# A change to a kernel

A Trainium2 kernel in raw Bass. Each change is traced through the code before it is run; then its result is given, and at the end why.

## The inputs

From the reference program:

~~~python
kernel_name = 'mk_macaron_d1_jaxref_r8_b28879'
_drawn_inputs = setup_inputs
def setup_inputs(seed: int=0):
    np.random.seed(seed)
    _w = jnp.asarray
    def _L0_attn_setup():
        import jax, jax.numpy as jnp
        import numpy as np
        D_MODEL = 256
        D_HEAD = 128
        N_HEADS = 16
        D_LATENT = 64
        B = 2
        S = 256
        key = jax.random.key(seed)
        ks = jax.random.split(key, 6)
        sc = 0.02
        return {'x': jax.random.normal(ks[0], (B, S, D_MODEL), jnp.float32), 'W_down': jax.random.normal(ks[1], (D_LATENT, D_MODEL), jnp.float32) * sc, 'W_uk': jax.random.normal(ks[2], (N_HEADS * D_HEAD, D_LATENT), jnp.float32) * sc, 'W_uv': jax.random.normal(ks[3], (N_HEADS * D_HEAD, D_LATENT), jnp.float32) * sc, 'W_q': jax.random.normal(ks[4], (N_HEADS * D_HEAD, D_MODEL), jnp.float32) * sc, 'W_o': jax.random.normal(ks[5], (D_MODEL, N_HEADS * D_HEAD), jnp.float32) * sc}
    _L0_attn_in = _L0_attn_setup()
    def _L0_ffn_setup():
        import jax, jax.numpy as jnp
        import numpy as np
        import math
        NUM_EXPERTS = 12
        TOP_K = 2
        CAP_FACTOR = 1.25
        key = jax.random.key(seed)
        k0, k1, k2, k3, k4 = jax.random.split(key, 5)
        B, S, H, F = (4, 512, 256, 32)
        hidden_states = jax.random.normal(k0, (B, S, H), jnp.float32)
        gate_w = jax.random.normal(k1, (NUM_EXPERTS, H), jnp.float32) * 0.02
        w1 = jax.random.normal(k2, (NUM_EXPERTS, F, H), jnp.float32) * 0.02
        w2 = jax.random.normal(k3, (NUM_EXPERTS, H, F), jnp.float32) * 0.02
        w3 = jax.random.normal(k4, (NUM_EXPERTS, F, H), jnp.float32) * 0.02
        return dict(hidden_states=hidden_states, gate_w=gate_w, w1=w1, w2=w2, w3=w3)
    _L0_ffn_in = _L0_ffn_setup()
    _d = {'L0_attn_x': _L0_attn_in['x'], 'L0_attn_W_down': _L0_attn_in['W_down'], 'L0_attn_W_uk': _L0_attn_in['W_uk'], 'L0_attn_W_uv': _L0_attn_in['W_uv'], 'L0_attn_W_q': _L0_attn_in['W_q'], 'L0_attn_W_o': _L0_attn_in['W_o'], 'L0_ffn_gate_w': _L0_ffn_in['gate_w'], 'L0_ffn_w1': _L0_ffn_in['w1'], 'L0_ffn_w2': _L0_ffn_in['w2'], 'L0_ffn_w3': _L0_ffn_in['w3']}
    _x0 = _d['L0_attn_x']
    _d['L0_attn_x'] = jax.random.normal(jax.random.fold_in(jax.random.key(seed), 1), (2, 512, 256), dtype=_x0.dtype)
    del _x0
    return _d
def setup_inputs(seed=0):
    import zlib
    import numpy as np
    out = dict(_drawn_inputs(seed))
    spreads = {}
    factors = {'L0_attn_W_down': 7.206,
     'L0_attn_W_uk': 8.0,
     'L0_attn_W_uv': 6.324,
     'L0_attn_W_q': 8.0,
     'L0_attn_W_o': 6.436,
     'L0_ffn_gate_w': 8.0,
     'L0_ffn_w1': 8.0,
     'L0_ffn_w2': 8.0,
     'L0_ffn_w3': 8.0}
    for name, (base, spread) in spreads.items():
        noise = np.random.default_rng([zlib.crc32(name.encode()), seed]).standard_normal(out[name].shape)
        drawn = base * np.exp(spread * noise) if base else spread * noise
        out[name] = jnp.asarray(drawn.astype(out[name].dtype))
    for name, factor in factors.items():
        out[name] = (out[name] * factor).astype(out[name].dtype)
    return out
~~~

## The kernel

This version passes the check below. Parts that the changes do not touch are left out, as marked.

~~~python
import concourse.bass as bass
from concourse import mybir
from contextlib import ExitStack
def bass_macaron_moe_mla_moe(
    nc: bass.Bass,
    x_in: bass.AP,
    W_down: bass.AP,
    W_uk: bass.AP,
    W_uv: bass.AP,
    W_q: bass.AP,
    W_o: bass.AP,
    gate_w: bass.AP,
    w1: bass.AP,
    w2: bass.AP,
    w3: bass.AP,
    out: bass.AP,
):
    F32 = mybir.dt.float32
    BF16 = mybir.dt.bfloat16
    FP16 = mybir.dt.float16
    I32 = mybir.dt.int32
    ALU = mybir.AluOpType
    ACT = mybir.ActivationFunctionType
    AX = mybir.AxisListType
    P = 128
    B, SEQ, D = x_in.shape
    T = B * SEQ
    NB = T // P
    SB = SEQ // P
    DC = D // P
    HALF = T // 2
    HB = HALF // P
    E, F, _ = w1.shape
    EF = E * F
    FC = EF // P
    EPC = P // F
    CAP = -(-T * 5 // (E * 4))
    LAT = W_down.shape[0]
    H = W_uk.shape[0] // P
    NP = H // 2
    SCALE = 1.0 / float(P) ** 0.5
    EPS = 1e-5
    HUGE = 1.5e38
    HEAD_UNITS = [[(0, 2, 0), (0, 0, 3 * P)], [(0, 3, 0)], [(0, 1, 0), (1, 1, 2 * P)],
                  [(1, 2, 0), (1, 0, 3 * P)], [(1, 3, 0)]]
    HU = len(HEAD_UNITS)
    UNITS = 2 * HU
    LAST_UNIT = [2, 4]
    SCORE_BANK = [0, 1, 7, 2, 0, 1, 2, 0, 1, 7]
    HELD_BY = [-3, -2, -1, -4, 0, 1, 3, 4, 5, None]
    OUT_BANK = [2, 0, 1, 7, 3, 2, 5, 4]
    x_d = x_in.rearrange("b s d -> (b s) d").rearrange("(n p) d -> p n d", p=P)
    out_d = out.rearrange("b s d -> (b s) d").rearrange("(n p) d -> p n d", p=P)
    ctx = ExitStack()
    with ctx:
        def sb(name, shape, dt):
            return ctx.enter_context(nc.sbuf_tensor(name, shape, dt))
        def sem(name):
            return ctx.enter_context(nc.semaphore(name))
        ident = sb("ident", [P, P], F32)
# ... lines 61 to 67 left out
        X = sb("X", [P, NB, D], F32)
# ... lines 69 to 121 left out
        uc = wqo[:, :, :].rearrange("p a n -> p (a n)").bitcast(BF16).rearrange("p (h t) -> p h t", h=H)
        woT_buf = sb("woT_buf", [P, 2, H * D], BF16)
        woT = [woT_buf[:, part, :].rearrange("p (h d) -> p h d", h=H) for part in range(2)]
        c_hi = woT_buf[:, :, :].rearrange("p a n -> p (a n)").rearrange("p (i n c) -> p i n c", i=NP, n=NB)
        wuv_hl = [sb("wuv_hi", [P, H, LAT], BF16), sb("wuv_lo", [P, H, LAT], BF16)]
        c_lo = ffn_buf[:, :, :].rearrange("p a n -> p (a n)").bitcast(BF16).rearrange("p (i n c) -> p i n c", i=NP, n=NB)
# ... lines 128 to 130 left out
        latT_lo = sb("latT_lo", [P, T], BF16)
        lat = sb("lat", [P, NB, 2 * LAT + 1], BF16)
        stage = sb("stage", [P, 2, T], BF16)
        prob = sb("prob", [P, 2, SEQ], F32)
        pT_hi = sb("pT_hi", [P, 2, SEQ], FP16)
        pT_lo = sb("pT_lo", [P, 2, SEQ], FP16)
        nmax = sb("nmax", [P, UNITS, 2], F32)
        rsum = sb("rsum", [P, B, SB], F32)
        craw = sb("craw", [P, B, SB, LAT], F32)
        cst = sb("cst", [P, B, SB, LAT], F32)
        bank = [ctx.enter_context(nc.psum_tensor(f"bank{i}", [P, 512], F32)) for i in range(8)]
# ... lines 142 to 186 left out
        n_lo = sem("n_lo")
# ... lines 188 to 190 left out
        u_ps = sem("u_ps")
        u_hi = sem("u_hi")
        u_lo = sem("u_lo")
        u_moved = [sem(f"u_moved{t}") for t in range(2)]
        s_ps = sem("s_ps")
        max_ready = sem("max_ready")
        prob_ready = sem("prob_ready")
        pT_ps = sem("pT_ps")
        pThi_ready = sem("pThi_ready")
        pTlo_ready = sem("pTlo_ready")
        ctx_ps = sem("ctx_ps")
        rsum_ready = sem("rsum_ready")
        ctx_free = sem("ctx_free")
        cst_ready = sem("cst_ready")
        chi_ready = sem("chi_ready")
        clo_ready = sem("clo_ready")
        chi_last = sem("chi_last")
        clo_last = sem("clo_last")
        cT_early = sem("cT_early")
        cT_mid = sem("cT_mid")
# ... lines 211 to 223 left out
        N_W = 2 * DC + 3
        GATE_AT = D + DC * LAT
        def tokens(t):
            return slice(t * HALF, (t + 1) * HALF)
        def blk(n):
            return slice(n * P, (n + 1) * P)
        def beyond(i, j):
            return isinstance(i, int) and i * UNITS + j >= NP * UNITS
        @block.sync
        def _(sp):
            sp.dma_start(X[:, 0:HB // 2, :], x_d[:, 0:HB // 2, :]).then_inc(ld["x0"], 16)
            sp.dma_start(w3n[:, :, :], w3.rearrange("e f d -> (e f) d").rearrange("(j p) d -> p j d", p=P)).then_inc(ld["w3"], 16)
            sp.dma_start(gaten[:, :], gate_w).then_inc(ld["gate"], 16)
            for c in range(DC):
                sp.dma_start(w2n[:, c, :].rearrange("p (e f) -> p e f", e=E),
                             w2[:, blk(c), :].rearrange("e p f -> p e f")).then_inc(ld["w2"], 16)
            sp.dma_start(wdn[:, :], W_down).then_inc(ld["wd"], 16)
            sp.dma_start(wq, W_q.rearrange("(h p) d -> p h d", p=P)).then_inc(ld["wq"], 16)
            sp.dma_start(wuk[:, :, :], W_uk.rearrange("(h p) l -> p h l", p=P)).then_inc(ld["wuk"], 16)
            sp.dma_start(wo, W_o.rearrange("(c p) n -> p c n", p=P)).then_inc(ld["wo"], 16)
            sp.dma_start(wuv[:, :, :], W_uv.rearrange("(h p) l -> p h l", p=P)).then_inc(ld["wuv"], 16)
            sp.wait_ge(woT_hi, 8)
            def transpose_context(i, first, until, done):
                for part, c in enumerate((c_hi, c_lo)):
                    sp.dma_start_transpose(cT[:, i, part, first:until, :],
                                           c[:, i, first:until, :].rearrange("p n c -> p (n c)")).then_inc(done, 16)
            for i in range(NP):
                for t in range(2):
                    sp.wait_ge(u_lo, i * 2 + (t + 1))
                    for side in range(2):
                        for part in range(2):
                            sp.dma_start(uc[LAT * part:LAT * (part + 1), i * 2 + side:i * 2 + side + 1, tokens(t)],
                                         stage[LAT * side:LAT * (side + 1), part:part + 1, tokens(t)]).then_inc(u_moved[t], 16)
                if i >= 2:
                    sp.wait_ge(clo_ready, B + 2 * B * (i - 1))
                    transpose_context(i - 2, 0, NB, cT_early)
            sp.wait_ge(clo_ready, B + 2 * B * (NP - 1))
            transpose_context(NP - 2, 0, NB, cT_mid)
            for b in range(B):
                sp.wait_ge(clo_ready, B + 2 * B * (NP - 1) + b + 1)
                sp.wait_ge(clo_last, b + 1)
                transpose_context(NP - 1, SB * b, SB * (b + 1), cT_last[b])
            for n in range(NB):
                sp.wait_ge(x_added[2], n + 1)
                sp.dma_start(out_d[:, n, :], X[:, n, :]).then_inc(stored, 16)
            sp.wait_ge(stored, 16 * NB)
        @block.gpsimd
        def _(pool):
            nc.gpsimd.memset(onesb[:, :], 1.0).then_inc(ones_ready, 1)
            nc.gpsimd.memset(ident[:, :], 0.0)
            nc.gpsimd.memset(tri[:, :], 1.0)
# ... lines 275 to 296 left out
            def ffn(L):
                for c in range(DC):
                    pool.wait_ge(xT_32[L], c + 1)
                    nc.gpsimd.tensor_tensor(xT_lo[:, c, tokens(0)], xT[:, c, :], xT_hi[:, c, tokens(0)],
                                            ALU.subtract).then_inc(xTlo_ready[2 * L], 1)
                if L == 0:
                    pool.wait_ge(w_lo, N_W + 1)
                    nc.gpsimd.tensor_copy(gate_parts[:, :, 0, :], gateT[:, :, :]).then_inc(gate_step, 1)
                    pool.wait_ge(gate_step, 1)
                    nc.gpsimd.tensor_tensor(gate_rest[:, :, :], gateT[:, :, :], gate_parts[:, :, 0, :], ALU.subtract).then_inc(gate_step, 1)
                    pool.wait_ge(gate_step, 2)
                    nc.gpsimd.tensor_copy(gate_parts[:, :, 1, :], gate_rest[:, :, :]).then_inc(gate_step, 1)
                    pool.wait_ge(gate_step, 3)
                    nc.gpsimd.tensor_tensor(gate_parts[:, :, 2, :], gate_rest[:, :, :], gate_parts[:, :, 1, :], ALU.subtract).then_inc(gate_step, 1)
                for s in (0, 1, 3):
                    t, j = divmod(s, FC)
                    pool.wait_ge(hThi_ready[L], s + 1)
                    nc.gpsimd.tensor_tensor(hT_lo[:, j, tokens(t)], g[:, j, tokens(t)], hT_hi[:, j, tokens(t)],
                                            ALU.subtract).then_inc(hTlo_pool[L], 1)
            ffn(0)
            pool.wait_ge(ld["wuv"], 16)
            nc.gpsimd.tensor_copy(wuv_hl[0][:, :, :], wuv[:, :, :]).then_inc(wuv_hi, 1)
            pool.wait_ge(wuv_hi, 1)
            nc.gpsimd.tensor_tensor(wuv_hl[1][:, :, :], wuv[:, :, :], wuv_hl[0][:, :, :], ALU.subtract).then_inc(wuv_lo, 1)
            pool.wait_ge(n_hi, 4)
            def divide_context(i, side):
                for b in range(B):
                    of_head = slice(LAT * side, LAT * (side + 1))
                    pool.wait_ge(rsum_ready, i * (2 * B) + (side * B + b + 1))
                    pool.wait_ge(ctx_free, i * (2 * B) + (side * B + B + b + 1))
                    nc.gpsimd.tensor_tensor(cst[:, b, :, :], craw[:, b, :, :],
                                            rsum[:, b, :].unsqueeze(2).to_broadcast([P, SB, LAT]), ALU.mult).then_inc(cst_ready, 1)
                    pool.wait_ge(cst_ready, i * (2 * B) + (side * B + b + 1))
                    hi, lo = (c[:, bass.ds(i, 1), SB * b:SB * (b + 1), of_head].rearrange("p i n l -> p (i n) l") for c in (c_hi, c_lo))
                    nc.gpsimd.tensor_copy(hi, cst[:, b, :, :]).then_inc(chi_ready, 1)
                    pool.wait_ge(chi_ready, i * (2 * B) + (side * B + b + 1))
                    nc.gpsimd.tensor_tensor(lo, cst[:, b, :, :], hi, ALU.subtract).then_inc(clo_ready, 1)
            with pool.Fori(0, NP - 1) as i:
                for side in range(2):
                    divide_context(i, side)
            divide_context(NP - 1, 0)
            ffn(1)
        @block.scalar
        def _(act):
            act.dma_start(X[:, HB // 2:HB, :], x_d[:, HB // 2:HB, :]).then_inc(ld["x0"], 16)
            act.dma_start(w1n[:, :, :], w1.rearrange("e f d -> (e f) d").rearrange("(j p) d -> p j d", p=P)).then_inc(ld["w1"], 16)
            act.dma_start(X[:, HB:NB, :], x_d[:, HB:NB, :]).then_inc(ld["x1"], 16)
            def layernorm_std(i, t):
                act.wait_ge(var_ready[i], t + 1)
                half = slice(t * HB, (t + 1) * HB)
                nc.scalar.activation(std[:, half], ve[:, half], ACT.Sqrt).then_inc(std_ready[i], 1)
# ... lines 348 to 354 left out
            def ffn(L):
                def copy_h1(s):
                    act.wait_ge(h_ps[L], s + 1)
                    if s >= 2:
                        act.wait_ge(z_ready[L], s - 1)
                    nc.scalar.copy(h1c[:, s % 2, :], bank[2 * (s % 2)][:, :]).then_inc(h1_ready[L], 1)
                def silu(s):
                    t, j = divmod(s, FC)
                    act.wait_ge(z_ready[L], s + 1)
                    nc.scalar.activation(g[:, j, tokens(t)], g[:, j, tokens(t)], ACT.Silu).then_inc(silu_ready[L], 1)
                def split_h(s):
                    t, j = divmod(s, FC)
                    act.wait_ge(hw_ready[L], s + 1)
                    nc.scalar.copy(hT_hi[:, j, tokens(t)], g[:, j, tokens(t)]).then_inc(hThi_ready[L], 1)
                copy_h1(0)
                split_xT(L, 1)
                copy_h1(1)
                silu(0)
                silu(1)
                act.wait_ge(dlt_ready[L], 1)
                nc.scalar.activation(share[:, 0, :], dlt[:, :], ACT.Tanh, scale=-0.5)
                nc.scalar.activation(share[:, 1, :], dlt[:, :], ACT.Tanh, scale=0.5).then_inc(share_ready[L], 1)
                copy_h1(2)
                copy_h1(3)
                silu(2)
                silu(3)
                split_h(0)
                split_h(1)
                copy_h1(4)
                silu(4)
                split_h(2)
                copy_h1(5)
                silu(5)
                for s in range(3, 2 * FC):
                    split_h(s)
# ... lines 390 to 405 left out
            for k in range(2 * DC):
                t, c = divmod(k, DC)
                act.wait_ge(xT_ps[1], k + 1)
                nc.scalar.copy(xT_hi[:, c, tokens(t)], bank[k][:, :]).then_inc(xThi_ready[1], 1)
            def split_woT(k):
                act.wait_ge(woT_ps, k + 1)
                nc.scalar.copy(woT[0][:, 2 * k:2 * k + 2, :].rearrange("p h d -> p (h d)"), bank[4 + k % 3][:, :]).then_inc(woT_hi, 1)
            def split_N(k):
                act.wait_ge(n_ps, k + 1)
                nc.scalar.copy(Nv[0][:, 2 * k:2 * k + 2, :].rearrange("p h d -> p (h d)"), bank[3 + k][:, :]).then_inc(n_hi, 1)
            def split_queries(i, t):
                if not isinstance(i, int):
                    act.wait_ge(u_moved[t], i * 64)
                act.wait_ge(u_ps, i * 2 + (t + 1))
                nc.scalar.copy(stage[:, 0, tokens(t)], bank[7][:, :]).then_inc(u_hi, 1)
            def exponent(i, j):
                u = j % UNITS
                act.wait_ge(max_ready, i * UNITS + (j + 1))
                for n, (b, q, at) in enumerate(HEAD_UNITS[u % HU]):
                    cols = slice(at, at + P * (q + 1))
                    last = nc.scalar.activation(prob[:, u % 2, cols], bank[SCORE_BANK[u]][:, cols], ACT.Exp,
                                                bias=nmax[:, u, n:n + 1])
                last.then_inc(prob_ready, 1)
            def split(i, j):
                act.wait_ge(pT_ps, i * UNITS + (j + 1))
                nc.scalar.copy(pT_hi[:, j % 2, :], bank[3 + j % 2][:, :]).then_inc(pThi_ready, 1)
            def attention_step(i, j, queries=True):
                if not beyond(i, j + 3):
                    exponent(i, j + 3)
                if queries and j in (1, 3):
                    split_queries(i + 1, j // 2)
                if not beyond(i, j + 2):
                    split(i, j + 2)
            for k in range(3):
                split_woT(k)
# ... lines 441 to 443 left out
            for t in range(2):
                act.wait_ge(lat_ps, t + 1)
                nc.scalar.copy(latT_hi[:, tokens(t)], bank[t][:, :]).then_inc(lat_hi, 1)
            split_queries(0, 1)
            act.wait_ge(lat_ps, 3)
            nc.scalar.copy(lat[:, :, 0:LAT], bank[2][:, :].rearrange("p (n l) -> p n l", n=NB)).then_inc(lat_hi, 1)
            for k in range(4):
                split_N(k)
            exponent(0, 0)
            exponent(0, 1)
            split(0, 0)
            exponent(0, 2)
            split(0, 1)
            attention_step(0, 0)
            with act.Fori(0, NP - 1) as i:
                for j in range(1, UNITS + 1):
                    attention_step(i, j)
            for j in range(1, UNITS - 2):
                attention_step(NP - 1, j, queries=False)
            def split_last_context(b):
                act.wait_ge(ctx_free, (H - 1) * B + B + b + 1)
                nc.scalar.copy(c_hi[:, NP - 1, SB * b:SB * (b + 1), LAT:2 * LAT], cst[:, b, :, :]).then_inc(chi_last, 1)
            split_last_context(0)
            split_last_context(1)
# ... lines 468 to 472 left out
        def _(dve):
# ... lines 474 to 512 left out
            def over_experts(v):
                return v.unsqueeze(2).to_broadcast([P, NB, E])
# ... lines 515 to 613 left out
            def split_woT(k):
                dve.wait_ge(woT_hi, k + 1)
                hi, lo = (w[:, 2 * k:2 * k + 2, :].rearrange("p h d -> p (h d)") for w in woT)
                nc.vector.tensor_tensor(lo, bank[4 + k % 3][:, :], hi, ALU.subtract).then_inc(woT_lo, 1)
            def split_N(k):
                dve.wait_ge(n_hi, k + 1)
                hi, lo = (m[:, 2 * k:2 * k + 2, :].rearrange("p h d -> p (h d)") for m in Nv)
                nc.vector.tensor_tensor(lo, bank[3 + k][:, :], hi, ALU.subtract).then_inc(n_lo, 1)
            def split_queries(i, t):
                dve.wait_ge(u_hi, i * 2 + (t + 1))
                nc.vector.tensor_tensor(stage[:, 1, tokens(t)], bank[7][:, :], stage[:, 0, tokens(t)],
                                        ALU.subtract).then_inc(u_lo, 1)
            def row_max(i, j):
                u = j % UNITS
                dve.wait_ge(s_ps, i * UNITS + (j + 1))
                parts = HEAD_UNITS[u % HU]
                src = bank[SCORE_BANK[u]]
                if len({q for _, q, _ in parts}) == 1:
                    last = nc.vector.tensor_reduce(nmax[:, u, 0:len(parts)], src[:, :].rearrange("p (a n) -> p a n", a=len(parts)),
                                                   AX.X, ALU.max, negate=True)
                else:
                    for n, (b, q, at) in enumerate(parts):
                        last = nc.vector.tensor_reduce(nmax[:, u, n:n + 1], src[:, at:at + P * (q + 1)], AX.X, ALU.max, negate=True)
                last.then_inc(max_ready, 1)
            def split(i, j):
                dve.wait_ge(pThi_ready, i * UNITS + (j + 1))
                nc.vector.tensor_tensor(pT_lo[:, j % 2, :], bank[3 + j % 2][:, :], pT_hi[:, j % 2, :],
                                        ALU.subtract).then_inc(pTlo_ready, 1)
            def take_context(i, side, b):
                src = bank[5 + b][:, 0:SB * (LAT + 1)].rearrange("p (q l) -> p q l", q=SB)
                dve.wait_ge(clo_ready, i * (2 * B) + (side * B + 1 + b))
                dve.wait_ge(ctx_ps, i * (2 * B) + (side * B + b + 1))
                nc.vector.reciprocal(rsum[:, b, :], src[:, :, LAT]).then_inc(rsum_ready, 1)
                nc.vector.tensor_copy(craw[:, b, :, :], src[:, :, 0:LAT]).then_inc(ctx_free, 1)
            def normalise_last(b):
                src = bank[5 + b][:, 0:SB * (LAT + 1)].rearrange("p (q l) -> p q l", q=SB)
                dve.wait_ge(clo_ready, (H - 1) * B + 1 + b)
                dve.wait_ge(ctx_ps, (H - 1) * B + b + 1)
                nc.vector.reciprocal(rsum[:, b, :], src[:, :, LAT]).then_inc(rsum_ready, 1)
                dve.wait_ge(rsum_ready, (H - 1) * B + b + 1)
                nc.vector.tensor_tensor(cst[:, b, :, :], src[:, :, 0:LAT],
                                        rsum[:, b, :].unsqueeze(2).to_broadcast([P, SB, LAT]), ALU.mult).then_inc(ctx_free, 1)
            def attention_step(i, j, queries=True):
                side, unit = divmod(j - 1, HU)
                if j and unit in LAST_UNIT:
                    take_context(i, side, LAST_UNIT.index(unit))
                if not beyond(i, j + 1):
                    split(i, j + 1)
                if not beyond(i, j + 4):
                    row_max(i, j + 4)
                if queries and j in (1, 3):
                    split_queries(i + 1, j // 2)
            for k in range(3):
                split_woT(k)
            split_queries(0, 0)
            for k in range(3, 8):
                split_woT(k)
            for t in range(2):
                dve.wait_ge(lat_hi, t + 1)
                nc.vector.tensor_tensor(latT_lo[:, tokens(t)], bank[t][:, :], latT_hi[:, tokens(t)],
                                        ALU.subtract).then_inc(lat_lo, 1)
            split_queries(0, 1)
            dve.wait_ge(lat_hi, 3)
            nc.vector.tensor_tensor(lat[:, :, LAT + 1:2 * LAT + 1], bank[2][:, :].rearrange("p (n l) -> p n l", n=NB),
                                    lat[:, :, 0:LAT], ALU.subtract).then_inc(lat_lo, 1)
            nc.vector.memset(rsum[:, :, :], 0.0).then_inc(ctx_free, B)
            nc.vector.memset(cst[:, :, :, :], 0.0).then_inc(clo_ready, B)
            for k in range(4):
                split_N(k)
            for j in range(4):
                row_max(0, j)
            split(0, 0)
            attention_step(0, 0)
            with dve.Fori(0, NP - 1) as i:
                for j in range(1, UNITS + 1):
                    attention_step(i, j)
            for j in range(1, UNITS - 2):
                attention_step(NP - 1, j, queries=False)
            def split_last_context(b):
                dve.wait_ge(chi_last, b + 1)
                hi, lo = (c[:, NP - 1, SB * b:SB * (b + 1), LAT:2 * LAT] for c in (c_hi, c_lo))
                nc.vector.tensor_tensor(lo, cst[:, b, :, :], hi, ALU.subtract).then_inc(clo_last, 1)
            def add_attention(n):
                dve.wait_ge(attn_ps, n + 1)
                nc.vector.tensor_tensor(X[:, n, :], X[:, n, :], bank[OUT_BANK[n]][:, 0:D], ALU.add).then_inc(x_added[1], 1)
# ... lines 699 to 715 left out
        def _(pe):
            mm = nc.tensor.matmul
            def split_product(dst, left, right, K, start=True, stop=True):
                terms = [(0, 0, k) for k in range(K)] + [(0, 1, k) for k in range(K)] + [(1, 0, k) for k in range(K)]
                for n, (a, b, k) in enumerate(terms):
                    last = mm(dst, left(k)[a], right(k)[b], start=start and n == 0, stop=stop and n == len(terms) - 1)
                return last
# ... lines 723 to 728 left out
            def ffn(L):
                HIDDEN = [(0, n, w, k) for n in range(2) for w in range(2) for k in range(DC)]
                HI = len(HIDDEN)
# ... lines 732 to 773 left out
                FIRST, SECOND = (slice(k * NB * E, (k + 1) * NB * E) for k in range(2))
# ... lines 775 to 790 left out
                def positions():
                    rank_within(1, False, True).then_inc(pos_ps[L], 1)
# ... lines 793 to 876 left out
            def transpose_W_o(k):
                if k < 3:
                    pe.wait_ge(m_lo, k + 1)
                else:
                    pe.wait_ge(woT_lo, k - 2)
                for h in range(2):
                    for c in range(DC):
                        at = D * h + P * c
                        last = nc.tensor.transpose(bank[4 + k % 3][:, at:at + P], wo[:, c, blk(2 * k + h)], ident[:, :])
                last.then_inc(woT_ps, 1)
            def queries(i, t):
                if not (isinstance(i, int) and t == 0):
                    pe.wait_ge(u_lo, i * 2 + t)
                split_product(bank[7][:, :],
                              lambda k: [m[:, k, bass.ds(i * 2, 2), :].rearrange("p h l -> p (h l)") for m in Mq],
                              lambda k: [xT_hi[:, k, tokens(t)], xT_lo[:, k, tokens(t)]], DC).then_inc(u_ps, 1)
            def scores(i, j):
                u = j % UNITS
                first_use = {0: 0, 2: 1}
                if u in first_use:
                    pe.wait_ge(u_moved[first_use[u]], i * 64 + 64 * (j // UNITS + 1))
                if HELD_BY[u] is None:
                    if not (isinstance(i, int) and i == NP - 1):
                        pe.wait_ge(u_lo, i * 2 + 4)
                else:
                    held = HELD_BY[u] + j - u
                    if not (isinstance(i, int) and i * UNITS + held < 0):
                        pe.wait_ge(prob_ready, i * UNITS + (held + 1))
                dst = bank[SCORE_BANK[u]]
                for n, (b, q, at) in enumerate(HEAD_UNITS[u % HU]):
                    cols = slice(at, at + P * (q + 1))
                    keys = slice(SEQ * b, SEQ * b + P * (q + 1))
                    queries_of = uc[:, i * 2 + j // HU, SEQ * b + P * q:SEQ * b + P * (q + 1)]
                    mm(dst[:, cols], queries_of, latT_hi[:, keys], start=True, stop=False)
                    mm(dst[:, cols], queries_of, latT_lo[:, keys], start=False, stop=False)
                    last = mm(dst[:, cols][:, P * q:], identb[:, :], maskneg[:, :], start=False, stop=True)
                last.then_inc(s_ps, 1)
            def transposes(i, j):
                pe.wait_ge(prob_ready, i * UNITS + (j + 1))
                if not (isinstance(i, int) and i == 0 and j < 2):
                    pe.wait_ge(pTlo_ready, i * UNITS + (j - 1))
                for k in range(SB):
                    last = nc.tensor.transpose(bank[3 + j % 2][:, blk(k)], prob[:, j % 2, blk(k)], ident[:, :])
                last.then_inc(pT_ps, 1)
            def context(i, j):
                unit = j % HU
                if unit == 0 or unit == 2:
                    pe.wait_ge(ctx_free, i * (2 * B) + (j // HU * B + unit // 2 + 1))
                pe.wait_ge(pTlo_ready, i * UNITS + (j + 1))
                for b, q, at in HEAD_UNITS[unit]:
                    dst = bank[5 + b][:, q * (LAT + 1):(q + 1) * (LAT + 1)]
                    for k in range(q + 1):
                        n = SB * b + k
                        p_hi, p_lo = (p[:, j % 2, at + P * k:at + P * (k + 1)] for p in (pT_hi, pT_lo))
                        mm(dst, p_hi, lat[:, n, 0:LAT + 1], start=(k == 0), stop=False)
                        mm(dst[:, 0:LAT], p_hi, lat[:, n, LAT + 1:2 * LAT + 1], start=False, stop=False)
                        last = mm(dst, p_lo, lat[:, n, 0:LAT + 1], start=False, stop=(k == q))
                if unit in LAST_UNIT:
                    last.then_inc(ctx_ps, 1)
            def attention_step(i, j, with_queries=True):
                if with_queries and j in (1, 3):
                    queries(i + 1, j // 2)
                if not beyond(i, j + 4):
                    scores(i, j + 4)
                context(i, j)
                if not beyond(i, j + 2):
                    transposes(i, j + 2)
            for k in range(3):
                transpose_W_o(k)
# ... lines 946 to 967 left out
                                         lambda _: [w[:, 4 * k + h, :] for w in wuv_hl],
                                         lambda _: [w[:, 4 * k + h, :] for w in woT], 1)
                last.then_inc(n_ps, 1)
            pe.wait_ge(lat_lo, 3)
            for j in range(3):
                scores(0, j)
            pe.wait_ge(n_lo, 4)
            transposes(0, 0)
            scores(0, 3)
            transposes(0, 1)
            attention_step(0, 0)
            with pe.Fori(0, NP - 1) as i:
                for j in range(1, UNITS + 1):
                    attention_step(i, j)
            TERMS = [(0, 0), (0, 1), (1, 0)]
            def project(n, first, until):
                for i in range(first, until):
                    for part, w in TERMS:
                        last = mm(bank[OUT_BANK[n]][:, 0:D], cT[:, i, part, n, :], Nv[w][:, i, :],
                                  start=(i == 0 and (part, w) == TERMS[0]), stop=(i == NP - 1 and (part, w) == TERMS[-1]))
                if until == NP:
                    last.then_inc(attn_ps, 1)
            for j in range(1, UNITS):
                attention_step(NP - 1, j, with_queries=False)
            pe.wait_ge(cT_early, 16 * 2 * (NP - 2))
            for n in range(HB):
                project(n, 0, NP - 2)
            pe.wait_ge(cT_mid, 16 * 2)
            pe.wait_ge(cT_last[0], 16 * 2)
            for n in range(HB):
# ... lines 998 to 1007 left out
_INS = ['L0_attn_x', 'L0_attn_W_down', 'L0_attn_W_uk', 'L0_attn_W_uv', 'L0_attn_W_q', 'L0_attn_W_o',
        'L0_ffn_gate_w', 'L0_ffn_w1', 'L0_ffn_w2', 'L0_ffn_w3']
_OUTS = [((2, 512, 256), 'float32')]
def kernel(**inputs):
# ... lines 1012 to 1017 left out
    for name in _INS:
        a = _np.ascontiguousarray(inputs[name])
        arrays[f"in_{name}_dram"] = a
        args.append(nc.dram_tensor(f"in_{name}_dram", a.shape, _mybir.dt.from_np(a.dtype), kind="ExternalInput").ap())
    for i, (shape, dtype) in enumerate(_OUTS):
        dt = _mybir.dt.from_np(_np.dtype(dtype))
        args.append(nc.dram_tensor(f"out_{i}_dram", shape, dt, kind="ExternalOutput").ap())
# ... lines 1025 to 1029 left out
~~~

## The check

Each version is built for the chip and then run in the instruction-level simulator with its race detector on. The run must end, and the outputs must be finite and agree with the reference within bounds. A version can fail by a data race, a semaphore race, a deadlock, NaN or inf, wrong values, a read of memory that it has not written, or a refusal by the build. The simulator fills memory that was never written with NaN and refuses most reads of bytes that still belong to an earlier tile.

## Change 1, to the kernel above

~~~diff
--- before.py
+++ after.py
@@ -46,8 +46,13 @@
     HU = len(HEAD_UNITS)
     UNITS = 2 * HU
     LAST_UNIT = [2, 4]
-    SCORE_BANK = [0, 1, 7, 2, 0, 1, 2, 0, 1, 7]
-    HELD_BY = [-3, -2, -1, -4, 0, 1, 3, 4, 5, None]
+    SCORE_BANK = [0, 1, 7, 2, 0, 1, 2, 0, 1, 2]
+    HELD_BY = [-3, -2, None, -1, 0, 1, 3, 4, 5, 6]
+    LEAD = 7
+    BY_DMA = [1, 3, 6, 8]
+    BY_PE = [u for u in range(UNITS) if u not in BY_DMA]
+    ND, NPE = len(BY_DMA), len(BY_PE)
+    PROBS = 5
     OUT_BANK = [2, 0, 1, 7, 3, 2, 5, 4]
     x_d = x_in.rearrange("b s d -> (b s) d").rearrange("(n p) d -> p n d", p=P)
     out_d = out.rearrange("b s d -> (b s) d").rearrange("(n p) d -> p n d", p=P)
@@ -131,7 +136,9 @@
         latT_lo = sb("latT_lo", [P, T], BF16)
         lat = sb("lat", [P, NB, 2 * LAT + 1], BF16)
         stage = sb("stage", [P, 2, T], BF16)
-        prob = sb("prob", [P, 2, SEQ], F32)
+        prob = sb("prob", [P, PROBS, SEQ], F32)
+        prob_hl = sb("prob_hl", [P, 2, 2, SEQ], FP16)
+        turned = sb("turned", [P, 2, 2, SEQ], FP16)
         pT_hi = sb("pT_hi", [P, 2, SEQ], FP16)
         pT_lo = sb("pT_lo", [P, 2, SEQ], FP16)
         nmax = sb("nmax", [P, UNITS, 2], F32)
@@ -195,6 +202,10 @@
         s_ps = sem("s_ps")
         max_ready = sem("max_ready")
         prob_ready = sem("prob_ready")
+        prob_hi = sem("prob_hi")
+        prob_lo = sem("prob_lo")
+        prob_turned = [sem(f"prob_turned{r}") for r in range(2)]
+        turned_used = sem("turned_used")
         pT_ps = sem("pT_ps")
         pThi_ready = sem("pThi_ready")
         pTlo_ready = sem("pTlo_ready")
@@ -227,6 +238,9 @@
             return slice(t * HALF, (t + 1) * HALF)
         def blk(n):
             return slice(n * P, (n + 1) * P)
+        def in_order(units, i, j):
+            assert j % UNITS in units
+            return i * len(units) + (j // UNITS * len(units) + units.index(j % UNITS))
         def beyond(i, j):
             return isinstance(i, int) and i * UNITS + j >= NP * UNITS
         @block.sync
@@ -247,18 +261,38 @@
                 for part, c in enumerate((c_hi, c_lo)):
                     sp.dma_start_transpose(cT[:, i, part, first:until, :],
                                            c[:, i, first:until, :].rearrange("p n c -> p (n c)")).then_inc(done, 16)
+            def move_queries(i, t):
+                sp.wait_ge(u_lo, i * 2 + (t + 1))
+                for side in range(2):
+                    for part in range(2):
+                        sp.dma_start(uc[LAT * part:LAT * (part + 1), i * 2 + side:i * 2 + side + 1, tokens(t)],
+                                     stage[LAT * side:LAT * (side + 1), part:part + 1, tokens(t)]).then_inc(u_moved[t], 16)
+            def turn_probabilities(i, j):
+                d = in_order(BY_DMA, i, j)
+                sp.wait_ge(prob_lo, d + 1)
+                if d >= 2:
+                    sp.wait_ge(turned_used, d - 1)
+                for part in range(2):
+                    sp.dma_start_transpose(turned[:, d % 2, part, :].rearrange("p (k q) -> p k q", k=SB),
+                                           prob_hl[:, d % 2, part, :]).then_inc(prob_turned[d % 2], 16)
+            for i in range(2):
+                for t in range(2):
+                    move_queries(i, t)
+            for j in BY_DMA[:2]:
+                turn_probabilities(0, j)
             for i in range(NP):
-                for t in range(2):
-                    sp.wait_ge(u_lo, i * 2 + (t + 1))
-                    for side in range(2):
-                        for part in range(2):
-                            sp.dma_start(uc[LAT * part:LAT * (part + 1), i * 2 + side:i * 2 + side + 1, tokens(t)],
-                                         stage[LAT * side:LAT * (side + 1), part:part + 1, tokens(t)]).then_inc(u_moved[t], 16)
-                if i >= 2:
-                    sp.wait_ge(clo_ready, B + 2 * B * (i - 1))
-                    transpose_context(i - 2, 0, NB, cT_early)
-            sp.wait_ge(clo_ready, B + 2 * B * (NP - 1))
-            transpose_context(NP - 2, 0, NB, cT_mid)
+                turn_probabilities(i, 6)
+                if 0 < i < NP - 1:
+                    move_queries(i + 1, 1)
+                turn_probabilities(i, 8)
+                if i > 0:
+                    sp.wait_ge(clo_ready, B + 2 * B * i)
+                    transpose_context(i - 1, 0, NB, cT_mid if i == NP - 1 else cT_early)
+                if i < NP - 1:
+                    turn_probabilities(i + 1, 1)
+                    turn_probabilities(i + 1, 3)
+                if i < NP - 2:
+                    move_queries(i + 2, 0)
             for b in range(B):
                 sp.wait_ge(clo_ready, B + 2 * B * (NP - 1) + b + 1)
                 sp.wait_ge(clo_last, b + 1)
@@ -319,22 +353,39 @@
             pool.wait_ge(wuv_hi, 1)
             nc.gpsimd.tensor_tensor(wuv_hl[1][:, :, :], wuv[:, :, :], wuv_hl[0][:, :, :], ALU.subtract).then_inc(wuv_lo, 1)
             pool.wait_ge(n_hi, 4)
-            def divide_context(i, side):
-                for b in range(B):
-                    of_head = slice(LAT * side, LAT * (side + 1))
-                    pool.wait_ge(rsum_ready, i * (2 * B) + (side * B + b + 1))
-                    pool.wait_ge(ctx_free, i * (2 * B) + (side * B + B + b + 1))
-                    nc.gpsimd.tensor_tensor(cst[:, b, :, :], craw[:, b, :, :],
-                                            rsum[:, b, :].unsqueeze(2).to_broadcast([P, SB, LAT]), ALU.mult).then_inc(cst_ready, 1)
-                    pool.wait_ge(cst_ready, i * (2 * B) + (side * B + b + 1))
-                    hi, lo = (c[:, bass.ds(i, 1), SB * b:SB * (b + 1), of_head].rearrange("p i n l -> p (i n) l") for c in (c_hi, c_lo))
-                    nc.gpsimd.tensor_copy(hi, cst[:, b, :, :]).then_inc(chi_ready, 1)
-                    pool.wait_ge(chi_ready, i * (2 * B) + (side * B + b + 1))
-                    nc.gpsimd.tensor_tensor(lo, cst[:, b, :, :], hi, ALU.subtract).then_inc(clo_ready, 1)
+            def divide_context(i, side, b):
+                of_head = slice(LAT * side, LAT * (side + 1))
+                pool.wait_ge(rsum_ready, i * (2 * B) + (side * B + b + 1))
+                pool.wait_ge(ctx_free, i * (2 * B) + (side * B + B + b + 1))
+                nc.gpsimd.tensor_tensor(cst[:, b, :, :], craw[:, b, :, :],
+                                        rsum[:, b, :].unsqueeze(2).to_broadcast([P, SB, LAT]), ALU.mult).then_inc(cst_ready, 1)
+                pool.wait_ge(cst_ready, i * (2 * B) + (side * B + b + 1))
+                hi, lo = (c[:, bass.ds(i, 1), SB * b:SB * (b + 1), of_head].rearrange("p i n l -> p (i n) l") for c in (c_hi, c_lo))
+                nc.gpsimd.tensor_copy(hi, cst[:, b, :, :]).then_inc(chi_ready, 1)
+                pool.wait_ge(chi_ready, i * (2 * B) + (side * B + b + 1))
+                nc.gpsimd.tensor_tensor(lo, cst[:, b, :, :], hi, ALU.subtract).then_inc(clo_ready, 1)
+            def low_part(i, j):
+                d = in_order(BY_DMA, i, j)
+                r = BY_DMA.index(j % UNITS) % 2
+                pool.wait_ge(prob_hi, d + 1)
+                if not (isinstance(i, int) and i == 0 and j in BY_DMA[:2]):
+                    pool.wait_ge(prob_turned[r], i * (16 * ND) + 32 * ((j // UNITS * ND + BY_DMA.index(j % UNITS)) // 2))
+                nc.gpsimd.tensor_tensor(prob_hl[:, r, 1, :], prob[:, j % PROBS, :], prob_hl[:, r, 0, :],
+                                        ALU.subtract).then_inc(prob_lo, 1)
+            for j in (1, 3, 6):
+                low_part(0, j)
             with pool.Fori(0, NP - 1) as i:
-                for side in range(2):
-                    divide_context(i, side)
-            divide_context(NP - 1, 0)
+                low_part(i, 8)
+                divide_context(i, 0, 0)
+                low_part(i, UNITS + 1)
+                divide_context(i, 0, 1)
+                low_part(i, UNITS + 3)
+                divide_context(i, 1, 0)
+                low_part(i, UNITS + 6)
+                divide_context(i, 1, 1)
+            low_part(NP - 1, 8)
+            for b in range(B):
+                divide_context(NP - 1, 0, b)
             ffn(1)
         @block.scalar
         def _(act):
@@ -414,27 +465,39 @@
                 act.wait_ge(n_ps, k + 1)
                 nc.scalar.copy(Nv[0][:, 2 * k:2 * k + 2, :].rearrange("p h d -> p (h d)"), bank[3 + k][:, :]).then_inc(n_hi, 1)
             def split_queries(i, t):
-                if not isinstance(i, int):
+                if not (isinstance(i, int) and i == 0):
                     act.wait_ge(u_moved[t], i * 64)
                 act.wait_ge(u_ps, i * 2 + (t + 1))
                 nc.scalar.copy(stage[:, 0, tokens(t)], bank[7][:, :]).then_inc(u_hi, 1)
             def exponent(i, j):
                 u = j % UNITS
                 act.wait_ge(max_ready, i * UNITS + (j + 1))
+                if (u - PROBS) % UNITS in BY_DMA and not (isinstance(i, int) and i == 0 and j < PROBS):
+                    act.wait_ge(prob_lo, in_order(BY_DMA, i, j - PROBS) + 1)
                 for n, (b, q, at) in enumerate(HEAD_UNITS[u % HU]):
                     cols = slice(at, at + P * (q + 1))
-                    last = nc.scalar.activation(prob[:, u % 2, cols], bank[SCORE_BANK[u]][:, cols], ACT.Exp,
+                    last = nc.scalar.activation(prob[:, u % PROBS, cols], bank[SCORE_BANK[u]][:, cols], ACT.Exp,
                                                 bias=nmax[:, u, n:n + 1])
                 last.then_inc(prob_ready, 1)
+            def high_part(i, j):
+                d = BY_DMA.index(j % UNITS)
+                act.wait_ge(prob_ready, i * UNITS + (j + 1))
+                if not (isinstance(i, int) and i == 0 and j in BY_DMA[:2]):
+                    act.wait_ge(prob_turned[d % 2], i * (16 * ND) + 32 * ((j // UNITS * ND + d) // 2))
+                nc.scalar.copy(prob_hl[:, d % 2, 0, :], prob[:, j % PROBS, :]).then_inc(prob_hi, 1)
             def split(i, j):
-                act.wait_ge(pT_ps, i * UNITS + (j + 1))
-                nc.scalar.copy(pT_hi[:, j % 2, :], bank[3 + j % 2][:, :]).then_inc(pThi_ready, 1)
+                n = in_order(BY_PE, i, j)
+                r = BY_PE.index(j % UNITS) % 2
+                act.wait_ge(pT_ps, n + 1)
+                nc.scalar.copy(pT_hi[:, r, :], bank[3 + r][:, :]).then_inc(pThi_ready, 1)
             def attention_step(i, j, queries=True):
-                if not beyond(i, j + 3):
-                    exponent(i, j + 3)
-                if queries and j in (1, 3):
-                    split_queries(i + 1, j // 2)
-                if not beyond(i, j + 2):
+                if not beyond(i, j + LEAD - 1):
+                    exponent(i, j + LEAD - 1)
+                    if (j + LEAD - 1) % UNITS in BY_DMA:
+                        high_part(i, j + LEAD - 1)
+                if queries and j in (8, 10):
+                    split_queries(i + 2, (j - 8) // 2)
+                if not beyond(i, j + 2) and (j + 2) % UNITS in BY_PE:
                     split(i, j + 2)
             for k in range(3):
                 split_woT(k)
@@ -449,16 +512,21 @@
             nc.scalar.copy(lat[:, :, 0:LAT], bank[2][:, :].rearrange("p (n l) -> p n l", n=NB)).then_inc(lat_hi, 1)
             for k in range(4):
                 split_N(k)
-            exponent(0, 0)
-            exponent(0, 1)
+            for t in range(2):
+                split_queries(1, t)
+            for j in range(LEAD - 1):
+                exponent(0, j)
+                if j in BY_DMA:
+                    high_part(0, j)
             split(0, 0)
-            exponent(0, 2)
-            split(0, 1)
-            attention_step(0, 0)
-            with act.Fori(0, NP - 1) as i:
-                for j in range(1, UNITS + 1):
+            for j in range(8):
+                attention_step(0, j)
+            with act.Fori(0, NP - 2) as i:
+                for j in range(8, 8 + UNITS):
                     attention_step(i, j)
-            for j in range(1, UNITS - 2):
+            for j in range(8, 8 + UNITS):
+                attention_step(NP - 2, j, queries=False)
+            for j in range(8, UNITS):
                 attention_step(NP - 1, j, queries=False)
             def split_last_context(b):
                 act.wait_ge(ctx_free, (H - 1) * B + B + b + 1)
@@ -636,8 +704,10 @@
                         last = nc.vector.tensor_reduce(nmax[:, u, n:n + 1], src[:, at:at + P * (q + 1)], AX.X, ALU.max, negate=True)
                 last.then_inc(max_ready, 1)
             def split(i, j):
-                dve.wait_ge(pThi_ready, i * UNITS + (j + 1))
-                nc.vector.tensor_tensor(pT_lo[:, j % 2, :], bank[3 + j % 2][:, :], pT_hi[:, j % 2, :],
+                n = in_order(BY_PE, i, j)
+                r = BY_PE.index(j % UNITS) % 2
+                dve.wait_ge(pThi_ready, n + 1)
+                nc.vector.tensor_tensor(pT_lo[:, r, :], bank[3 + r][:, :], pT_hi[:, r, :],
                                         ALU.subtract).then_inc(pTlo_ready, 1)
             def take_context(i, side, b):
                 src = bank[5 + b][:, 0:SB * (LAT + 1)].rearrange("p (q l) -> p q l", q=SB)
@@ -657,12 +727,12 @@
                 side, unit = divmod(j - 1, HU)
                 if j and unit in LAST_UNIT:
                     take_context(i, side, LAST_UNIT.index(unit))
-                if not beyond(i, j + 1):
+                if not beyond(i, j + 1) and (j + 1) % UNITS in BY_PE:
                     split(i, j + 1)
-                if not beyond(i, j + 4):
-                    row_max(i, j + 4)
-                if queries and j in (1, 3):
-                    split_queries(i + 1, j // 2)
+                if not beyond(i, j + LEAD):
+                    row_max(i, j + LEAD)
+                if queries and j in (8, 10):
+                    split_queries(i + 2, (j - 8) // 2)
             for k in range(3):
                 split_woT(k)
             split_queries(0, 0)
@@ -680,15 +750,18 @@
             nc.vector.memset(cst[:, :, :, :], 0.0).then_inc(clo_ready, B)
             for k in range(4):
                 split_N(k)
-            for j in range(4):
+            for t in range(2):
+                split_queries(1, t)
+            for j in range(LEAD):
                 row_max(0, j)
             split(0, 0)
-            attention_step(0, 0)
-            with dve.Fori(0, NP - 1) as i:
-                for j in range(1, UNITS + 1):
+            for j in range(8):
+                attention_step(0, j)
+            with dve.Fori(0, NP - 2) as i:
+                for j in range(8, 8 + UNITS):
                     attention_step(i, j)
-            for j in range(1, UNITS - 2):
-                attention_step(NP - 1, j, queries=False)
+            for j in range(8, 8 + UNITS):
+                attention_step(NP - 2, j, queries=False)
             def split_last_context(b):
                 dve.wait_ge(chi_last, b + 1)
                 hi, lo = (c[:, NP - 1, SB * b:SB * (b + 1), LAT:2 * LAT] for c in (c_hi, c_lo))
@@ -885,8 +958,10 @@
                         last = nc.tensor.transpose(bank[4 + k % 3][:, at:at + P], wo[:, c, blk(2 * k + h)], ident[:, :])
                 last.then_inc(woT_ps, 1)
             def queries(i, t):
-                if not (isinstance(i, int) and t == 0):
+                if not (isinstance(i, int) and i == 0 and t == 0):
                     pe.wait_ge(u_lo, i * 2 + t)
+                if not isinstance(i, int) and t == 0:
+                    pe.wait_ge(prob_ready, i * UNITS - UNITS + 3)
                 split_product(bank[7][:, :],
                               lambda k: [m[:, k, bass.ds(i * 2, 2), :].rearrange("p h l -> p (h l)") for m in Mq],
                               lambda k: [xT_hi[:, k, tokens(t)], xT_lo[:, k, tokens(t)]], DC).then_inc(u_ps, 1)
@@ -896,8 +971,7 @@
                 if u in first_use:
                     pe.wait_ge(u_moved[first_use[u]], i * 64 + 64 * (j // UNITS + 1))
                 if HELD_BY[u] is None:
-                    if not (isinstance(i, int) and i == NP - 1):
-                        pe.wait_ge(u_lo, i * 2 + 4)
+                    pe.wait_ge(u_lo, 4 if isinstance(i, int) and j < UNITS and i == 0 else i * 2 + (j // UNITS * 2 + 2))
                 else:
                     held = HELD_BY[u] + j - u
                     if not (isinstance(i, int) and i * UNITS + held < 0):
@@ -912,34 +986,44 @@
                     last = mm(dst[:, cols][:, P * q:], identb[:, :], maskneg[:, :], start=False, stop=True)
                 last.then_inc(s_ps, 1)
             def transposes(i, j):
+                n = in_order(BY_PE, i, j)
+                r = BY_PE.index(j % UNITS) % 2
                 pe.wait_ge(prob_ready, i * UNITS + (j + 1))
-                if not (isinstance(i, int) and i == 0 and j < 2):
-                    pe.wait_ge(pTlo_ready, i * UNITS + (j - 1))
+                if not (isinstance(i, int) and n < 2):
+                    pe.wait_ge(pTlo_ready, n - 1)
                 for k in range(SB):
-                    last = nc.tensor.transpose(bank[3 + j % 2][:, blk(k)], prob[:, j % 2, blk(k)], ident[:, :])
+                    last = nc.tensor.transpose(bank[3 + r][:, blk(k)], prob[:, j % PROBS, blk(k)], ident[:, :])
                 last.then_inc(pT_ps, 1)
             def context(i, j):
-                unit = j % HU
+                unit, u = j % HU, j % UNITS
                 if unit == 0 or unit == 2:
                     pe.wait_ge(ctx_free, i * (2 * B) + (j // HU * B + unit // 2 + 1))
-                pe.wait_ge(pTlo_ready, i * UNITS + (j + 1))
+                if u in BY_DMA:
+                    d = BY_DMA.index(u)
+                    pe.wait_ge(prob_turned[d % 2], i * (16 * ND) + 32 * ((j // UNITS * ND + d) // 2 + 1))
+                    parts = [turned[:, d % 2, part, :] for part in range(2)]
+                else:
+                    pe.wait_ge(pTlo_ready, in_order(BY_PE, i, j) + 1)
+                    parts = [p[:, BY_PE.index(u) % 2, :] for p in (pT_hi, pT_lo)]
                 for b, q, at in HEAD_UNITS[unit]:
                     dst = bank[5 + b][:, q * (LAT + 1):(q + 1) * (LAT + 1)]
                     for k in range(q + 1):
                         n = SB * b + k
-                        p_hi, p_lo = (p[:, j % 2, at + P * k:at + P * (k + 1)] for p in (pT_hi, pT_lo))
+                        p_hi, p_lo = (p[:, at + P * k:at + P * (k + 1)] for p in parts)
                         mm(dst, p_hi, lat[:, n, 0:LAT + 1], start=(k == 0), stop=False)
                         mm(dst[:, 0:LAT], p_hi, lat[:, n, LAT + 1:2 * LAT + 1], start=False, stop=False)
                         last = mm(dst, p_lo, lat[:, n, 0:LAT + 1], start=False, stop=(k == q))
+                if u in BY_DMA:
+                    last.then_inc(turned_used, 1)
                 if unit in LAST_UNIT:
                     last.then_inc(ctx_ps, 1)
             def attention_step(i, j, with_queries=True):
-                if with_queries and j in (1, 3):
-                    queries(i + 1, j // 2)
-                if not beyond(i, j + 4):
-                    scores(i, j + 4)
+                if with_queries and j in (8, 10):
+                    queries(i + 2, (j - 8) // 2)
+                if not beyond(i, j + LEAD):
+                    scores(i, j + LEAD)
                 context(i, j)
-                if not beyond(i, j + 2):
+                if not beyond(i, j + 2) and (j + 2) % UNITS in BY_PE:
                     transposes(i, j + 2)
             for k in range(3):
                 transpose_W_o(k)
@@ -968,17 +1052,21 @@
                                          lambda _: [w[:, 4 * k + h, :] for w in wuv_hl],
                                          lambda _: [w[:, 4 * k + h, :] for w in woT], 1)
                 last.then_inc(n_ps, 1)
+            for t in range(2):
+                queries(1, t)
             pe.wait_ge(lat_lo, 3)
-            for j in range(3):
+            for j in range(LEAD):
                 scores(0, j)
-            pe.wait_ge(n_lo, 4)
-            transposes(0, 0)
-            scores(0, 3)
-            transposes(0, 1)
-            attention_step(0, 0)
-            with pe.Fori(0, NP - 1) as i:
-                for j in range(1, UNITS + 1):
+                if j == 2:
+                    pe.wait_ge(n_lo, 4)
+                    transposes(0, 0)
+            for j in range(8):
+                attention_step(0, j)
+            with pe.Fori(0, NP - 2) as i:
+                for j in range(8, 8 + UNITS):
                     attention_step(i, j)
+            for j in range(8, 8 + UNITS):
+                attention_step(NP - 2, j, with_queries=False)
             TERMS = [(0, 0), (0, 1), (1, 0)]
             def project(n, first, until):
                 for i in range(first, until):
@@ -987,7 +1075,7 @@
                                   start=(i == 0 and (part, w) == TERMS[0]), stop=(i == NP - 1 and (part, w) == TERMS[-1]))
                 if until == NP:
                     last.then_inc(attn_ps, 1)
-            for j in range(1, UNITS):
+            for j in range(8, UNITS):
                 attention_step(NP - 1, j, with_queries=False)
             pe.wait_ge(cT_early, 16 * 2 * (NP - 2))
             for n in range(HB):
~~~

### Trace

1. The diff, in order.
- Constants: `SCORE_BANK`, `HELD_BY`, `LEAD = 7`, `BY_DMA = [1,3,6,8]`, `BY_PE = [0,2,4,5,7,9]`, `PROBS = 5`.
- Buffers: `prob` goes from 2 to 5 slots; `prob_hl` and `turned` are new, both fp16 [P,2,2,512]. Growth is 6 + 4 + 4 KiB per partition.
- Five semaphores: `prob_hi`, `prob_lo`, `prob_turned[2]`, `turned_used`. Helper: `in_order`.
- SP: `move_queries` and `turn_probabilities`, with a new order around `transpose_context`.
- Pool: `divide_context` per b, interleaved with `low_part`.
- ACT: `high_part`, exponent lead 6, queries two pairs ahead, splits only for `BY_PE`.
- DVE: the same shift, `row_max` lead 7.
- PE: `queries`, `scores`, `transposes`, `context` and loop ranges.

2. Score banks. Does each `HELD_BY` name the previous holder? Bank 0 is used by 0,4,7 (held -3,0,4). Bank 1 is used by 1,5,8 (-2,1,5). Bank 2 is used by 3,6,9 (-1,3,6). All match. Unit 2 is alone on bank 7 with the queries.

3. Bank 7. Is `scores(p,2)` ordered after the queries before it? It is issued at step (p-1,5), written (p-2,15). `queries(p,0)` and `(p,1)` go at (p-2,8) and (p-2,10). The wait is `i*2 + (j // UNITS * 2 + 2)`: in the loop j+7=22 gives 2i+6 = 2p+2. For p=0 it is 4, matching the prologue's `queries(1,t)`; for p=1 it is 4 again. In reverse, `queries(i+2,0)` waits for `prob_ready` at (i+2)*10-10+3 = 10i+13, which is the exponent of (i+1,2). `queries(1,0)` waits `u_lo >= 2`, before any scores. Closed.

4. `prob` slots. Exponent j overwrites j-5. If j-5 is in `BY_DMA`, the `prob_lo` wait covers Pool and also ACT's own `high_part`, since `low_part` waits for `prob_hi`. If it is in `BY_PE`, ACT's `split(j-5)` ran at step j-7, with its `pT_ps` wait, before exponent j at step j-6. The prologue is different: `exponent(0,5)` writes slot 0 before ACT's `split(0,0)`. Is `transposes(0,0)` finished? PE issues it after `scores(0,2)`; `exponent(0,5)` needs `max_ready` 6, hence `s_ps` 6, from `scores(0,5)`, which is later on PE. The Trainium skill's TensorE page says matmuls complete in program order, and a transpose is one. Closed by that chain.

5. `prob_hl`. D numbers the DMA units and the slot is D%2; ND=4 keeps parity. `high_part` and `low_part` wait `prob_turned[r] >= 32*(D//2)`, which is all earlier turns of that slot, each two DMAs of 16. D=0,1: none; D=2 (unit 6): 32; D=4 (unit 11): 64; D=31: 480. The next turn of the slot waits for `prob_lo`, after those waits, so no other increments can meet a threshold. SP reads after `prob_lo >= d+1`, itself after `prob_hi`. Each head unit fills all 512 columns, so all bytes are written.

6. `turned`. `context` waits for 32*(D//2+1). SP's `turned_used >= d-1` means the context of d-2 is done. The increment sits on units 1 and 3 mod 5, while `ctx_ps` sits on 2 and 4, so no instruction has both. The transposed layout is `turned[key,k,query]`, the same as the PE transposes; fp16 is a 2-byte dtype and the destination is SBUF. All transposing DMAs are on SP, so there is one transposing stream, as the DMA page demands.

7. `pT_hi`/`pT_lo` and banks 3/4. The index runs over `BY_PE`, with six units keeping parity. Does ACT's split n overwrite a slot still read by the context of n-2? `transposes(v)` follows `context(v-2)` on PE: v=4 against 0, v=5 against 2, v=7 against 4, v=9 against 5, v=10 against 7, v=12 against 9; each older unit is at most v-2. Bank reuse is held by `pTlo_ready >= n-1`. Closed.

8. Query moves. `split_queries(p,t)` waits `u_moved[t] >= 64p`. `move_queries(p,t)` needs `u_lo` produced after that wait, so thresholds of 64 cannot be filled by later DMAs. SP moves (0,0),(0,1),(1,0),(1,1), then (2,0) in i=0, (2,1) in i=1, up to (7,0) in i=5 and (7,1) in i=6. Each once, in `u_lo` order.

9. Possible cycle: PE, ACT, DVE. PE step j needs at most exponent j+4 (holder distance 3 or more), made at ACT step j-2 from `row_max` at DVE step j-3. DVE there needs split j-2, whose transposes are PE step j-4. Prologue: scores 4,5,6 need `prob_ready` 1,2,4, and ACT issues those with only `high_part(1)` and `(3)` between, which have no slot wait. `exponent(0,6)` needs `prob_lo` 1, from Pool's prologue.

10. Possible cycle: SP and Pool. ACT step 5's `high_part(11)` needs turn 6, hence context 1. Step 7's `high_part(13)` needs turn 8, context 3. Step 10's `high_part(16)` needs turn 11, context 6. Step 12's `high_part(18)` needs turn 13, context 8. Pool's `low_part(11)` follows division (0,0), DVE step 3; `low_part(13)` follows DVE step 5; `low_part(16)` follows DVE step 8 and first blocks `exponent(21)` at ACT step 15. DVE's `take_context` at step 15 needs division (1,1), behind `low_part(16)`, ready from ACT step 10. SP's `clo_ready >= 2+4i` follows turn (i,8), whose `low_part` Pool issues after that division. At the loop's end turn (i+1,3) needs context 8, then `move_queries(i+2,0)` needs PE step 8. All point backwards.

11. Counts. Contexts 0..5 give `cT_early` 6*32 = 192 = 16*2*(NP-2); context 6 goes to `cT_mid`. Context k is still transposed after `u_lo` of pair k+2 (k up to 5), as before, so what may share `cT` (left out) sees the same order. Pool lows: 3 + 7*4 + 1 = 32 = NP*ND. The uc index is at most 5*2+4 = 14 in the loop, 15 after.

12. Tail. ACT reaches split (7,9) at (6,17). DVE stops at (7,7), as the old range did; `split(7,9)` must be in the left-out DVE lines, as it had to be before. It now gives n=47 from `in_order`. `project(0)` uses bank 2, which unit 9 held; PE waited for `prob_ready` 80 in `transposes(7,9)`. Banks 3 and 4 are free after `pTlo_ready` 48, waited for in `context(7,9)`.

13. Space cannot be totalled, since most allocations are left out. `high_part` is SBUF fp32 to fp16 on ACT, `low_part` a Pool subtract in SBUF; neither touches PSUM.

14. No fault follows from the printed lines. The riskiest new access is `exponent(0,5)` over slot 0, closed by `transposes(0,0)` preceding `scores(0,5)` on PE. What remains is the space total and unseen lines. The forecast is a pass.

Verdict before the run: it passes the check (chance of passing: 82 in 100).

### Result

The version passed the check.

## Why change 1 passed

A near version failed with a data race:

~~~text
PsumBankConflict: PSUM bank conflict (core 0): Activation READ(bank7) and the earlier PE WRITE(bank7) both use PSUM bank 7, partitions 0-31, and nothing orders them: the earlier instruction is PE instruction #492 and engine Activation is only synchronized with PE instructions through #477.
Prior Instruction I-2169 :  PE Matmult out=[dt.float32@bank7_set+384:[[512, 128], [1, 128]]] in=[dt.bfloat16@maskneg_set:[[128, 128], [1, 128]], dt.bfloat16@identb_set:[[128, 128], [1, 128]]] start_tensor_calc=False stop_tensor_calc=True tile_size=(128, 128) tile_position=(0, 0)  update:S[s_ps]++1
[cut]
~~~

From that version to this one:

~~~diff
--- before.py
+++ after.py
@@ -763,6 +763,4 @@
             for j in range(8, 8 + UNITS):
                 attention_step(NP - 2, j, queries=False)
-            for j in range(8, UNITS - 1):
-                attention_step(NP - 1, j, queries=False)
             def split_last_context(b):
                 dve.wait_ge(chi_last, b + 1)
@@ -974,5 +972,5 @@
                     pe.wait_ge(u_moved[first_use[u]], i * 64 + 64 * (j // UNITS + 1))
                 if HELD_BY[u] is None:
-                    pe.wait_ge(u_lo, i * 2 + (j // UNITS * 2 + 2))
+                    pe.wait_ge(u_lo, 4 if isinstance(i, int) and j < UNITS and i == 0 else i * 2 + (j // UNITS * 2 + 2))
                 else:
                     held = HELD_BY[u] + j - u
~~~

The easiest place to break is bank 7 in the prologue. PE now issues `queries(1, t)` before the first scores, and `scores(0, 2)` writes the same bank. `queries(1,1)` waits for `u_lo` 3, so only the ACT and DVE reads of its result are still open. They end at `u_lo` 4, and the line `pe.wait_ge(u_lo, 4 if isinstance(i, int) and j < UNITS and i == 0 else ...)` waits for exactly that.

The near version computed `i*2 + (j // UNITS * 2 + 2)` = 2 there, already met. The message shows the result: a PE matmul with `maskneg` into `bank7_set+384`, updating `s_ps`, against an Activation read of bank 7. Column 384 is the last mask block of unit 2 (256 + 128). Units 0, 1 and 2 take 6 + 3 + 6 = 15 matmuls, and 477 + 15 = 492, so #477 is the last matmul of `queries(1,1)` if waits are not numbered. The reader is then likely `split_queries(1, 1)`.

The deciding rule is in the message and in the Trainium skill's PSUM page: two engines on one bank and quadrant must be ordered. From pair 1 on, the general formula gives the right count. The near version's extra DVE step in the last pair is also gone; what it did alone was not run.

On a chip. No chip run of this version is shown, and a pass in the simulator leaves that open.

The trace in hindsight. The forecast was right. Step 3 decided it: it took `scores(0,2)`, found 4 against the prologue's queries, and ran the later pairs (2i+6 = 2p+2). Step 3 is incomplete at one point: between `scores(0,2)` and `scores(1,2)` no queries intervene, so its reverse wait does not cover `exponent(0,2)`. That is closed by `scores(0,6)`, whose held unit 3 gives `prob_ready` 4, earlier on PE. Step 12 rested on left-out DVE lines for `split(7,9)`, and step 13 left the space total open; the pass settles both for the build and the simulator. Steps 9 and 10 argued freedom from deadlock by step distances, and the run agrees.

To carry over. When work that shares a PSUM bank is hoisted into a prologue, recompute the first trip's semaphore threshold by hand: the steady-state formula may count only the increments of the old order.
